# A change to a kernel

A Trainium2 kernel in raw Bass. Each change is traced through the code before it is run; then its result is given, and at the end why.

## The inputs

From the reference program:

~~~python
kernel_name = 'mk_cond_seq_d4_seqx_r8_96ba7b'
~~~

The reference program's inputs, by name, type and shape:

~~~text
x: float32 [16, 128, 128]
itok_B_0_7: int32 [16]
itok_B_6_14: int32 [16]
condB_theta: float32 [16]
condB_phi: float32 [16]
itok_B_0_15: int32 [16]
L0_cond_Wi: float32 [8, 128, 512]
L0_cond_bi: float32 [8, 512]
L0_cond_Wo: float32 [8, 512, 128]
L0_cond_bo: float32 [8, 128]
L0_cond_gamma: float32 [8, 128]
L0_cond_beta: float32 [8, 128]
L1_cond_ln_g: float32 [128]
L1_cond_ln_b: float32 [128]
L1_cond_subj_emb: float32 [32, 64]
L1_cond_hyp_w1: float32 [64, 128]
L1_cond_hyp_b1: float32 [128]
L1_cond_hyp_w2: float32 [128, 128]
L1_cond_hyp_b2: float32 [128]
L1_cond_sty_w1: float32 [128, 64]
L1_cond_sty_b1: float32 [64]
L1_cond_sty_w2: float32 [64, 256]
L1_cond_sty_b2: float32 [256]
L1_cond_router_w: float32 [128, 8]
L1_cond_exp_w1: float32 [8, 128, 512]
L1_cond_exp_b1: float32 [8, 512]
L1_cond_exp_w2: float32 [8, 512, 128]
L1_cond_exp_b2: float32 [8, 128]
L3_cond_down_W: float32 [32, 128]
L3_cond_down_b: float32 [32]
L3_cond_up_W: float32 [128, 32]
L3_cond_up_b: float32 [128]
L3_cond_expert_W: float32 [16, 32, 32]
L3_cond_expert_b: float32 [16, 32]
L3_cond_domain_emb: float32 [16, 32]
L3_cond_ln_gamma: float32 [128]
L3_cond_ln_beta: float32 [128]
~~~

## The kernel

This version passes the check below. Parts that the changes do not touch are left out, as marked.

~~~python
from contextlib import ExitStack
import concourse.bass as bass
from concourse import mybir
F32 = mybir.dt.float32
BF16 = mybir.dt.bfloat16
I32 = mybir.dt.int32
U32 = mybir.dt.uint32
ALU = mybir.AluOpType
ACT = mybir.ActivationFunctionType
AX = mybir.AxisListType
P = 128
ROUND = 12582912.0
TWO_PI_HI = 6.28125
TWO_PI_LO = 0.0019353071795864769
PI = 3.1415925
FAR = 1.0e6
def small_layout(sizes):
    at, cols = {}, 0
    for name, width in sizes:
        at[name] = (cols, width)
        cols += width
    return at, cols
def conditional_layers_kernel(nc, x, ids3, l0_wi, l0_wo, l0_rows, small_in, exp_w1, exp_w2, exp_b2,
                              l3_w, l3_rows, out, small_sizes, subjects):
    NB, S, D = x.shape
# ... lines 26 to 28 left out
    NS = subjects
    SE, SH, SM = (at[name][1] for name in ("emb", "hyp_w1", "sty_w1"))
    E3, A, _ = l3_w.shape
    FC = FF // P
    GS = 4
    NG = NB // GS
    GW = GS * D
    TOPK = 2
    NROW = NB * S
    BLOCKS = (TOPK * NROW + E1 * (P - 1)) // P
    KT = TOPK * NB
    ACT_HOTS = 12
    WARM_BLOCKS, WARM_L3 = 3, 10
    W0_SLOTS = 6
    WARM_START = 4
    LOOPS = 3
    RING, AHEAD = 8, 7
    EARLY = 2
    LAG = 2
    assert S == P and D == P and GW == 512 and FC * P == 512
    h_dram = nc.dram_tensor("h_rows", (NROW, D), F32, kind="Internal").ap()
    y_dram = nc.dram_tensor("expert_rows", (TOPK * NROW, D), F32, kind="Internal").ap()
    with ExitStack() as ctx:
        def sb(name, shape, dt=F32):
            return ctx.enter_context(nc.sbuf_tensor(name, shape, dt))
        def sem(name):
            return ctx.enter_context(nc.semaphore(name))
        bank = [ctx.enter_context(nc.psum_tensor(f"bank{i}", [P, 512], F32)) for i in range(8)]
# ... lines 57 to 62 left out
        col_i = sb("col_i", [P, P], I32)
        col_f = sb("col_f", [P, P])
        col_bf = sb("col_bf", [P, P], BF16)
        part_i = sb("part_i", [P, 1], I32)
        part_f = sb("part_f", [P, 1])
# ... lines 68 to 84 left out
        S_SIGN = col["sign"]
# ... lines 86 to 134 left out
        blk = sb("blk", [P, E1])
        blk_end = sb("blk_end", [P, E1])
        blk_start = sb("blk_start", [P, E1])
        slot_e = sb("slot_e", [P, TOPK, E1, NB])
        slot = sb("slot", [P, KT])
        blk_of = sb("blk_of", [P, KT])
        in_blk = sb("in_blk", [P, KT])
        hot_in = sb("hot_in", [P, KT, P], BF16)
        hot_blk = sb("hot_blk", [P, KT, 2, BLOCKS], BF16)
        hot_tmp = sb("hot_tmp", [P, KT, BLOCKS], BF16)
        minus_in_blk = sb("minus_in_blk", [P, ACT_HOTS])
        hot_off = sb("hot_off", [P, ACT_HOTS, P])
        blk_of_bf = sb("blk_of_bf", [P, KT], BF16)
        dest = sb("dest", [P, BLOCKS])
        wrap = sb("wrap", [P, BLOCKS])
        src_f = sb("src_f", [P, BLOCKS])
        pad = sb("pad", [P, BLOCKS])
        src_i = sb("src_i", [P, BLOCKS], I32)
        dest_i = sb("dest_i", [P, BLOCKS], I32)
        exp_cmp = sb("exp_cmp", [1, BLOCKS, E1])
        exp_f = sb("exp_f", [1, BLOCKS])
        exp_i = sb("exp_i", [1, BLOCKS], I32)
        soft = sb("soft", [P, NB, 8])
        soft_in = sb("soft_in", [P, NB, 8])
# ... lines 159 to 167 left out
        def of_rows0(size):
            first = taken[0]
            taken[0] += size
            assert taken[0] <= NB * 3 * D
            return flat0[:, first:first + size]
# ... lines 173 to 207 left out
        l_w1 = sem("l_w1")
# ... lines 209 to 222 left out
        vc = sem("vc")
# ... lines 224 to 250 left out
        a_hot = sem("a_hot")
        v_hot = sem("v_hot")
        g_hot = sem("g_hot")
        p_inv = sem("p_inv")
        v_idx = sem("v_idx")
        v_exp = sem("v_exp")
        g_w3 = sem("g_w3")
        p_m3 = sem("p_m3")
# ... lines 259 to 287 left out
            def __init__(self, eng, s):
                self.eng, self.s, self.n = eng, s, 0
            def do(self, ins):
                self.n += 1
                return ins.then_inc(self.s, 1)
            def settle(self):
                self.eng.wait_ge(self.s, self.n)
# ... lines 295 to 303 left out
        def _(sp):
            sp.dma_start(ids[:].rearrange("p k b -> p (k b)"), row(ids3).to_broadcast([NS, 3 * NB])).then_inc(l_ids, 16)
            sp.wait_ge(l_ids, 16)
            for b in range(NB):
# ... lines 308 to 315 left out
                sp.dma_start(rows0[:, b].rearrange("p i d -> p (i d)"),
                             l0_rows[bass.ds(e, 1)].rearrange("o i d -> o (i d)").to_broadcast([P, 3 * D]))\
                    .then_inc(l_rows0[b // GS], 16)
            sp.wait_ge(v_ids, 1)
# ... lines 320 to 322 left out
            for i in range(E1):
                sp.dma_start(w1[:, i, :], exp_w1[i]).then_inc(l_w1, 16)
                sp.dma_start(w2[:, i], exp_w2[i].rearrange("(c p) d -> p c d", p=P)).then_inc(l_w1, 16)
            sp.dma_start(b2_tab[:], exp_b2.rearrange("(o e) d -> o e d", o=1).to_broadcast([P, E1, D]))\
                .then_inc(l_w1, 16)
            sp.wait_ge(v_pro, 7)
# ... lines 329 to 343 left out
        def _(pool):
# ... lines 345 to 358 left out
            pool.wait_ge(k_pool, 10)
            g_.affine_select(out=behind[:], in_=behind[:], compare_op=ALU.is_ge, fill=0.0, base=0,
                             pattern=[[-1, P]], channel_multiplier=1).then_inc(k_pool, 1)
            g_.memset(scan_mask[:, :, 0:1], 0.0).then_inc(k_pool, 1)
# ... lines 363 to 366 left out
            def add_bo(g):
                pool.wait_ge(l_x[g], 16)
                pool.wait_ge(l_rows0[g], 16 * GS)
                if g >= 2:
                    pool.wait_ge(p_sum, g - 1)
                bs = slice(GS * g, GS * (g + 1))
                g_.tensor_tensor(x_bo[:, g % 2], x_sb[:, bs, :], rows0[:, bs, 0, :], ALU.add).then_inc(g_xbo, 1)
            turn = [0]
            def power(kind):
                turn[0] += 1
                pool.wait_ge(v_var, turn[0])
                g_.tensor_tensor(rstd[:, kind, :], veps[:, kind, :], minus_half[:, 0:GS], ALU.pow)\
                    .then_inc(g_rstd, 1)
            def scale_shift(g):
                pool.wait_ge(v_z0, g + 1)
                bs = slice(GS * g, GS * (g + 1))
                ch.do(g_.tensor_tensor(zg[:, g % 2], z0[:, g % 2], rows0[:, bs, 1, :], ALU.mult))
                ch.settle()
                g_.tensor_tensor(x1[:, bs, :], zg[:, g % 2], rows0[:, bs, 2, :], ALU.add).then_inc(g_x1, 1)
# ... lines 386 to 395 left out
            pool.wait_ge(v_ids, 1)
            over_a = lambda v: v[0:A, :].rearrange("p (b o) -> p b o", o=1).to_broadcast([A, NB, A])
            ch.do(g_.tensor_tensor(w3v[:], w3[:], over_a(valid), ALU.mult))
            ch.do(g_.tensor_tensor(eye3[:], eye3[:], over_a(invalid), ALU.mult))
# ... lines 400 to 402 left out
            pool.wait_ge(v_tmp, 1)
            g_.tensor_tensor(hot_blk[:, :, 1, :], hot_tmp[:],
                             col_bf[:, 1:KT + 1].rearrange("p (j o) -> p j o", o=1).to_broadcast([P, KT, BLOCKS]),
                             ALU.mult).then_inc(g_hot, 1)
            pool.wait_ge(v_idx, 1)
            for i in range(2):
                pool.wait_ge(st_h[i], 16 * NG // 2)
            def gather(n):
                if n >= RING:
                    pool.wait_ge(p_gT, n - RING + 1)
                g_.indirect_dma_start(got[:, n % RING, :], None, h_dram,
                                      bass.IndirectOffsetOnAxis(ap=src_i[:, n:n + 1], axis=0))\
                    .then_inc(gat[n % RING], 16)
            def scatter(n):
                if n == 0:
                    pool.wait_ge(v_idx, 2)
                pool.wait_ge(v_y, n + 1)
                g_.indirect_dma_start(y_dram, bass.IndirectOffsetOnAxis(ap=dest_i[:, n:n + 1], axis=0),
                                      y_blk[:, n % 4, :], None,
                                      bounds_check=TOPK * NROW - 1, oob_is_err=False)\
                    .then_inc(sca[n % 4], 16)
# ... lines 424 to 429 left out
            def power3(g):
                pool.wait_ge(v_var3, g + 1)
                g_.tensor_tensor(rs3[:, g % 2, :], ve3[:, g % 2, :], minus_half[:, 0:GS], ALU.pow)\
                    .then_inc(g_rstd3, 1)
            def shift3(g):
                if g == 1:
                    pool.wait_ge(v_zg3, 1)
                else:
                    pool.wait_ge(a_z3, g + 1)
                    ch.do(g_.tensor_tensor(zg3[:, g % 2], z3[:, g % 2],
                                           g3.rearrange("p (o d) -> p o d", o=1).to_broadcast([P, GS, D]), ALU.mult))
                    ch.settle()
                if g >= 2:
                    pool.wait_ge(s_out[g % 2], 16 * (g // 2))
                g_.tensor_tensor(o3[:, g % 2], zg3[:, g % 2],
                                 be3.rearrange("p (o d) -> p o d", o=1).to_broadcast([P, GS, D]), ALU.add)\
                    .then_inc(g_o3, 1)
            pool.wait_ge(l_rows3, 16)
# ... lines 448 to 453 left out
        def _(act):
            a_ = nc.scalar
            def store_rows(g):
                act.wait_ge(p_rt, g + 1)
                if g >= 2:
                    act.wait_ge(st_h[g % 2], 16 * (g // 2))
                a_.activation(h_row[:, g % 2], bank[7][:], ACT.Copy).then_inc(a_hrow, 1)
                act.wait_ge(a_hrow, g + 1)
                act.dma_start(h_dram.rearrange("(t p) d -> p t d", p=P)[:, GS * g:GS * (g + 1), :], h_row[:, g % 2])\
                    .then_inc(st_h[g % 2], 16)
            def load_x(g):
                act.dma_start(x_sb[:, GS * g:GS * (g + 1), :],
                              x[GS * g:GS * (g + 1)].rearrange("b s d -> s b d")).then_inc(l_x[g], 16)
# ... lines 467 to 470 left out
            def evac_xT(g):
                act.wait_ge(p_xT, g + 1)
                if g >= 2:
                    act.wait_ge(p_up, GS * (g - 1))
                a_.activation(xT[:, g % 2, :], bank[0][:], ACT.Copy).then_inc(a_xT, 1)
            def film_h(g):
                act.wait_ge(v_film, g + 1)
                if g >= 2:
                    act.wait_ge(p_rt, g - 1)
                for k in range(GS):
                    a_.activation(hT[:, g % 2, k * P:(k + 1) * P], bank[5][:, k * P:(k + 1) * P],
                                  ACT.Identity, bias=film[:, g % 2, 1, k:k + 1],
                                  scale=film[:, g % 2, 0, k:k + 1]).then_inc(a_hT, 1)
# ... lines 484 to 487 left out
            for b in range(NB):
# ... lines 489 to 496 left out
                g, k = divmod(b, GS)
                if k == 1 and g + 1 < NG:
                    evac_xT(g + 1)
                if k == 2 and g + 2 < NG:
                    load_x(g + 2)
                if b == GS + 3:
                    act.dma_start(rows3[:].rearrange("p i d -> p (i d)"),
                                  row(l3_rows.rearrange("i d -> (i d)")).to_broadcast([P, 3 * D]))\
                        .then_inc(l_rows3, 16)
                if b == GS + 3:
# ... lines 507 to 509 left out
                    a_.activation(g_ln[:], g_exp[:], ACT.Ln, bias=1.0).then_inc(a_soft, 1)
                if k == 0 and g >= 3:
                    film_h(g - 3)
                if k == 2 and g >= 3:
                    store_rows(g - 3)
            act.wait_ge(v_arg, 1)
# ... lines 516 to 519 left out
            act.wait_ge(v_min, 1)
            for j in range(ACT_HOTS):
                last = a_.activation(hot_off[:, j, :], col_f[:], ACT.Abs, bias=minus_in_blk[:, j:j + 1])
            last.then_inc(a_off, 1)
            act.wait_ge(a_off, 1)
            a_.activation(hot_in[:, KT - ACT_HOTS:KT, :], hot_off[:], ACT.Relu, bias=1.0, scale=-1.0)\
                .then_inc(a_hot, 1)
            for i in range(4):
# ... lines 528 to 531 left out
            def hidden(turn, k):
                n = turn * RING + k
                e = act.value_load(exp_i[0:1, bass.ds(n, 1)], min_val=0, max_val=E1 - 1)
                act.wait_ge(p_u, n + 1)
                if k >= 2:
                    act.wait_ge(p_y, n - 1)
                for c in range(FC):
                    last = a_.activation(hid[:, k % 2, c, :], bank[k % 2][:, c * P:(c + 1) * P], ACT.Relu,
                                         bias=cols[:, bass.ds(e * FC + (R_B1 + c), 1)])
                last.then_inc(a_hid, 1)
            act.wait_ge(v_exp, 1)
            for k in range(RING):
                hidden(0, k)
# ... lines 545 to 554 left out
            def evac_uT(g):
                act.wait_ge(p_uT, g + 1)
                if g >= 2:
                    act.wait_ge(p_res3, g - 1)
                a_.activation(uT[:, g % 2, :], bank[g % 2][:], ACT.Copy).then_inc(a_uT, 1)
            def gelu3(g):
                act.wait_ge(p_dn3, g + 1)
                if g >= 2:
                    act.wait_ge(p_up3, g - 1)
                a_.activation(a3[0:A, g % 2, :], bank[2 + g % 2][0:A, :], ACT.Gelu,
                              bias=cols[0:A, R_DB:R_DB + 1]).then_inc(a_gelu3, 1)
            def norm3(g):
                act.wait_ge(v_nmr3, g + 1)
                if g >= 2:
                    act.wait_ge(g_o3, g - 1)
                for k in range(GS if g < NG - 1 else GS // 2):
                    last = a_.activation(z3[:, g % 2, k, :], bank[4 + g][:, k * P:(k + 1) * P], ACT.Identity,
                                         bias=nmr3[:, g % 2, k:k + 1], scale=rs3[:, g % 2, k:k + 1])
                last.then_inc(a_z3, 1)
# ... lines 574 to 582 left out
        def _(pe):
            t_ = nc.tensor
            def mm(out_, lhsT, rhs, start=True, stop=True):
                return t_.matmul(out_, lhsT, rhs, start=start, stop=stop)
            def x_transposes(g):
                pe.wait_ge(l_x[g], 16)
                if g >= 1:
                    pe.wait_ge(a_xT, g)
                for k in range(GS):
                    last = t_.transpose(bank[0][:, k * P:(k + 1) * P], x_sb[:, GS * g + k, :], ident[:])
                last.then_inc(p_xT, 1)
            def keep_warm(n, rhs):
                for _ in range(n):
                    mm(bank[6][:, 0:rhs.shape[1]], ident[:], rhs).then_inc(p_warm, 1)
# ... lines 597 to 613 left out
                    mm(q_ga, sw2[:, 0:D], hyp_d[:])
                    mm(q_be, sw2[:, D:2 * D], hyp_d[:]).then_inc(p_pro, 1)
                    mm(q_c3[0:A], b3, pick_l3_valid[:], stop=False)
                    mm(q_c3[0:A], e3, pick_l3[:], start=False).then_inc(p_pro, 1)
            def up(b):
                pe.wait_ge(a_xT, b // GS + 1)
                pe.wait_ge(l_w0[b % W0_SLOTS], 32 * (b // W0_SLOTS + 1))
                if b >= 2:
                    pe.wait_ge(a_gelu, b - 1)
                for c in range(FC):
                    last = mm(bank[1 + b % 2][:, c * P:(c + 1) * P], wi[:, b % W0_SLOTS, c * P:(c + 1) * P],
                              xT[:, (b // GS) % 2, (b % GS) * P:(b % GS + 1) * P])
                last.then_inc(p_up, 1)
            def down(b):
                g, k = divmod(b, GS)
                pe.wait_ge(a_gelu, b + 1)
                if k == 0 and g >= 2:
                    pe.wait_ge(v_z0, g - 1)
                for c in range(FC):
                    last = mm(bank[3 + g % 2][:, k * P:(k + 1) * P], act0[:, b % 2, c, :], wo[:, b % W0_SLOTS, c, :],
                              start=(k == 0 and c == 0), stop=False)
                last.then_inc(p_down, 1)
                if k == GS - 1:
                    pe.wait_ge(g_xbo, g + 1)
                    mm(bank[3 + g % 2][:], ident[:], x_bo[:, g % 2].rearrange("p k d -> p (k d)"), start=False)\
                        .then_inc(p_sum, 1)
            def z_transposes(g):
                if g >= 1:
                    pe.wait_ge(a_hT, GS * g)
                else:
                    pe.wait_ge(v_pro, 6)
                for k in range(GS):
                    pe.wait_ge(v_z1, GS * g + k + 1)
                    last = t_.transpose(bank[5][:, k * P:(k + 1) * P], z1[:, g % 2, k, :], ident[:])
                last.then_inc(p_zT, 1)
            def route(g):
                if g >= 1:
                    pe.wait_ge(a_hrow, g)
                    pe.wait_ge(v_top, g)
                else:
                    pe.wait_ge(v_pro, 6)
                for k in range(GS):
                    pe.wait_ge(a_hT, GS * g + k + 1)
                    last = mm(bank[6][:, k * E1:(k + 1) * E1], hT[:, g % 2, k * P:(k + 1) * P], rw)
                last.then_inc(p_logit, 1)
                for k in range(GS):
                    last = t_.transpose(bank[7][:, k * P:(k + 1) * P], hT[:, g % 2, k * P:(k + 1) * P], ident[:])
                last.then_inc(p_rt, 1)
            hypernetwork(0)
            keep_warm(WARM_START, ident[:])
            for b in range(NB):
                g, k = divmod(b, GS)
                if k == 1 and g + 1 < NG:
                    x_transposes(g + 1)
                up(b)
                if b < 4:
                    hypernetwork(b + 1)
                if b >= 1:
                    down(b - 1)
                if k == 1 and g >= 3:
                    route(g - 3)
                if k == 1 and g >= 2:
                    z_transposes(g - 2)
            down(NB - 1)
            def l3_matrix(b):
                last = mm(bank[1 + b // GS][0:A, (b % GS) * D:(b % GS + 1) * D], w3v[:, b, :], uwT)
                if b % GS == GS - 1:
                    last.then_inc(p_m3, 1)
            pe.wait_ge(v_pro, 6)
            pe.wait_ge(a_xT, NG)
            pe.wait_ge(l_rows3, 16)
            mm(q_bias3, c3[:], uwT, stop=False)
            mm(q_bias3, ones_row[:], ub, start=False).then_inc(p_pro, 1)
            route(NG - 3)
            z_transposes(NG - 2)
            route(NG - 2)
            z_transposes(NG - 1)
            pe.wait_ge(g_w3, 1)
            pe.wait_ge(v_z0, NG)
            for b in range(NB // 4):
                l3_matrix(b)
            route(NG - 1)
            pe.wait_ge(v_top, NG)
            mm(bank[6][:, 128:256], behind[:], both[:].rearrange("p e t -> p (e t)"))
            mm(bank[6][:, 256:384], ones_bf[:], both[:].rearrange("p e t -> p (e t)")).then_inc(p_rank, 1)
            for b in range(NB // 4, NB):
                l3_matrix(b)
            pe.wait_ge(v_hot, 1)
            pe.wait_ge(g_hot, 1)
            pe.wait_ge(v_pro, 7)
            for j in range(KT):
                if j == KT - ACT_HOTS:
                    pe.wait_ge(a_hot, 1)
                if j % 4 == 0 and j < KT - ACT_HOTS:
                    pe.wait_ge(v_hot, j // 4 + 2)
                last = mm(bank[5][:, 0:2 * BLOCKS], hot_in[:, j, :],
                          hot_blk[:, j].rearrange("p a n -> p (a n)"), start=(j == 0), stop=(j == KT - 1))
            last.then_inc(p_inv, 1)
            pe.wait_ge(l_w1, 16 * (2 * E1 + 1))
            keep_warm(WARM_BLOCKS, w1[:, 0, :])
            pe.wait_ge(a_m3, 4)
            pe.wait_ge(v_idx, 1)
            pe.wait_ge(a_hrow, NG)
            def rows_T(turn, k):
                pe.wait_ge(gat[k % RING], 16 * (turn + (k // RING + 1)))
                if k >= 2:
                    pe.wait_ge(v_gT, turn * RING + (k - 1))
                t_.transpose(bank[6 + k % 2][:, 0:P], got[:, k % RING, :], ident[:]).then_inc(p_gT, 1)
            def blk_up(turn, k):
                n = turn * RING + k
                pe.wait_ge(v_gT, n + 1)
                pe.wait_ge(v_w1, n + 1)
                if k >= 2:
                    pe.wait_ge(a_hid, n - 1)
                for c in range(FC):
                    last = mm(bank[k % 2][:, c * P:(c + 1) * P], w1_now[:, k % 2, c * P:(c + 1) * P],
                              gotT[:, k % 2, :])
                last.then_inc(p_u, 1)
            def blk_down(turn, k, e):
                n = turn * RING + k
                pe.wait_ge(a_hid, n + 1)
                if k >= 2:
                    pe.wait_ge(v_y, n - 1)
                for c in range(FC):
                    last = mm(bank[4 + k % 2][:, 0:D], hid[:, k % 2, c, :],
                              w2[:, bass.ds(e, 1), c, :].rearrange("p o d -> p (o d)"),
                              start=(c == 0), stop=(c == FC - 1))
                last.then_inc(p_y, 1)
            def blk_step(turn, k):
                if k >= LAG + EARLY:
                    e = pe.value_load(exp_i[0:1, bass.ds(turn * RING + (k - LAG), 1)], min_val=0, max_val=E1 - 1)
                if k < BLOCKS:
                    blk_up(turn, k)
                if k + 1 < BLOCKS:
                    rows_T(turn, k + 1)
                if 1 <= k <= EARLY:
                    blk_down(0, k - 1, pe.value_load(exp_i[0:1, k - 1:k], min_val=0, max_val=E1 - 1))
                elif k >= LAG + EARLY:
                    blk_down(turn, k - LAG, e)
            rows_T(0, 0)
            for k in range(RING):
                blk_step(0, k)
            with pe.Fori(0, LOOPS) as turn:
                for k in range(RING, 2 * RING):
                    blk_step(turn, k)
            for k in range((LOOPS + 1) * RING, BLOCKS + LAG):
                blk_step(0, k)
            keep_warm(WARM_L3, w1[:, 0, :])
            def l3_T(g):
                pe.wait_ge(v_u3, GS * (g + 1))
                if g >= 2:
                    pe.wait_ge(a_uT, g - 1)
                for k in range(GS):
                    last = t_.transpose(bank[g % 2][:, k * P:(k + 1) * P], u_b[:, g % 2, k, :], ident[:])
                last.then_inc(p_uT, 1)
            def l3_down(g):
                pe.wait_ge(a_uT, g + 1)
                if g >= 2:
                    pe.wait_ge(a_gelu3, g - 1)
                for k in range(GS):
                    last = mm(bank[2 + g % 2][0:A, k * P:(k + 1) * P], dw_rot[:, GS * g + k, :],
                              uT[:, g % 2, k * P:(k + 1) * P])
                last.then_inc(p_dn3, 1)
            def l3_residual(g):
                for k in range(GS):
                    ks = slice(k * P, (k + 1) * P)
                    last = mm(bank[4 + g][:, ks], uT[:, g % 2, ks], rot[:, GS * g + k, :],
                              start=(k == 0), stop=False)
                last.then_inc(p_res3, 1)
            def l3_up(g):
                pe.wait_ge(a_gelu3, g + 1)
                for k in range(GS):
                    ks = slice(k * P, (k + 1) * P)
                    last = mm(bank[4 + g][:, ks], a3[:, g % 2, ks], m3[:, GS * g + k, :], start=False,
                              stop=(k == GS - 1))
                last.then_inc(p_up3, 1)
            pe.wait_ge(l_m3, 16)
            pe.wait_ge(v_y, BLOCKS)
            pe.wait_ge(v_rot, NB + 1)
            l3_T(0)
            for g in range(NG):
                l3_down(g)
                l3_residual(g)
                if g + 1 < NG:
                    l3_T(g + 1)
                l3_up(g)
        @block.vector
        def _(dve):
            v_ = nc.vector
            ch = Chain(dve, vc)
            do, settle = ch.do, ch.settle
            dve.wait_ge(k_pool, 4)
            v_.tensor_copy(col_f[:], col_i[:]).then_inc(k_dve, 1)
            v_.tensor_copy(col_bf[:], col_i[:]).then_inc(k_dve, 1)
            v_.tensor_copy(part_f[:], part_i[:]).then_inc(k_dve, 1)
            dve.wait_ge(l_ids, 16)
            do(v_.tensor_copy(ids_f[:], ids[:]))
            settle()
            dve.wait_ge(k_dve, 3)
            do(v_.tensor_scalar(id3_clip[:], ids_f[:, 2, :], 0.0, float(E3 - 1), ALU.max, ALU.min))
            do(v_.tensor_scalar(invalid[:], ids_f[:, 2, :], 0.0, None, ALU.is_ge))
            do(v_.tensor_scalar(pick_subj[:], ids_f[:, 1, :], part_f[0:NS, 0:1], None, ALU.is_equal))
            do(v_.tensor_scalar(pick_l3_valid[:], ids_f[0:E3, 2, :], part_f[0:E3, 0:1], None, ALU.is_equal))
            settle()
            do(v_.tensor_copy(id3_clip_i[:], id3_clip[0:1, :]))
            do(v_.tensor_scalar(pick_l3[:], id3_clip[0:E3, :], part_f[0:E3, 0:1], None, ALU.is_equal))
            do(v_.scalar_tensor_tensor(out=valid[:], in0=ids_f[:, 2, :], scalar=float(E3), in1=invalid[:],
                                       op0=ALU.is_lt, op1=ALU.mult))
            settle()
            v_.tensor_scalar(invalid[:], valid[:], -1.0, 1.0, ALU.mult, ALU.add).then_inc(v_ids, 1)
            dve.wait_ge(l_small, 16)
            do(v_.tensor_copy(arg[:, 0, :], angle))
            do(v_.tensor_scalar(arg[:, 1, :], angle, 1.5707963267948966, None, ALU.add))
            settle()
            do(v_.tensor_scalar(turns[:], arg[:], 0.15915494309189535, ROUND, ALU.mult, ALU.add))
            settle()
            do(v_.tensor_scalar(turns[:], turns[:], -ROUND, None, ALU.add))
            settle()
            do(v_.scalar_tensor_tensor(out=arg[:], in0=turns[:], scalar=-TWO_PI_HI, in1=arg[:],
# ... lines 833 to 836 left out
            settle()
            v_.tensor_scalar(arg[:], arg[:], PI, -PI, ALU.min, ALU.max).then_inc(v_arg, 1)
            dve.wait_ge(p_pro, 1)
            v_.tensor_copy(hyp_a[:], q_se[0:SE]).then_inc(v_pro, 1)
            dve.wait_ge(p_pro, 2)
            v_.tensor_scalar(hyp_b[:], q_h1, cols[:, R_H1:R_H1 + 1], 0.0, ALU.add, ALU.max).then_inc(v_pro, 1)
            dve.wait_ge(p_pro, 3)
            v_.tensor_scalar(hyp_c[:], q_h2, cols[:, R_H2:R_H2 + 1], None, ALU.add).then_inc(v_pro, 1)
            dve.wait_ge(p_pro, 4)
            v_.tensor_scalar(hyp_d[:], q_s1[0:SM], cols[0:SM, R_S1:R_S1 + 1], 0.0, ALU.add, ALU.max)\
                .then_inc(v_pro, 1)
            dve.wait_ge(p_pro, 5)
            do(v_.tensor_scalar(g_pre[:], q_ga, cols[:, R_S2:R_S2 + 1], None, ALU.add))
            v_.tensor_scalar(film_b[:], q_be, cols[:, R_S2 + 1:R_S2 + 2], None, ALU.add).then_inc(v_pro, 1)
            settle()
            v_.scalar_tensor_tensor(out=g_abs[:], in0=g_pre[:], scalar=-1.0, in1=g_pre[:],
# ... lines 853 to 858 left out
            def film_gain():
                dve.wait_ge(a_soft, 1)
                do(v_.tensor_tensor(film_g[:], g_pos[:], g_ln[:], ALU.add))
                settle()
            def stats(kind, src):
                for k in range(GS):
                    do(v_.bn_stats(st[:, kind, k, :], src(k)))
                settle()
                for k in range(GS):
                    do(v_.bn_aggr(mv[:, kind, k, :], st[:, kind, k, :]))
                settle()
            def l0_stats(g):
                dve.wait_ge(p_sum, g + 1)
                stats(0, lambda k: bank[3 + g % 2][:, k * P:(k + 1) * P])
                v_.tensor_scalar(veps[:, 0, :], mv[:, 0, :, 1], 1e-12, None, ALU.add).then_inc(v_var, 1)
            turns_of_power = [(0, 0), (1, 0)]
            for g in range(1, NG):
                turns_of_power += [(0, g), (2, g - 1), (1, g)]
            turns_of_power.append((2, NG - 1))
            def normalise(dst, src, kind, g):
                dve.wait_ge(g_rstd, turns_of_power.index((kind, g)) + 1)
                return [v_.tensor_scalar(dst[:, k, :], src(k), mv[:, kind, k, 0:1], rstd[:, kind, k:k + 1],
                                         ALU.subtract, ALU.mult) for k in range(GS)]
            def l0_norm(g):
                if g >= 2:
                    dve.wait_ge(g_x1, g - 1)
                normalise(z0[:, g % 2], lambda k: bank[3 + g % 2][:, k * P:(k + 1) * P], 0, g)[-1].then_inc(v_z0, 1)
            def l1_stats(g):
                dve.wait_ge(g_x1, g + 1)
                stats(1, lambda k: x1[:, GS * g + k, :])
                v_.tensor_scalar(veps[:, 1, :], mv[:, 1, :, 1], 1e-5, None, ALU.add).then_inc(v_var, 1)
            def l1_norm(g):
                if g >= 2:
                    dve.wait_ge(p_zT, g - 1)
                for ins in normalise(z1[:, g % 2], lambda k: x1[:, GS * g + k, :], 1, g):
                    ins.then_inc(v_z1, 1)
            g_col, b_col = cols[:, R_LG:R_LG + 1], cols[:, R_LB:R_LB + 1]
            def row_stats(g):
                dve.wait_ge(p_zT, g + 1)
                stats(2, lambda k: bank[5][:, k * P:(k + 1) * P])
                v_.tensor_scalar(veps[:, 2, :], mv[:, 2, :, 1], g_sq[:], 1e-8, ALU.mult, ALU.add)\
                    .then_inc(v_var, 1)
                if g >= 2:
                    dve.wait_ge(a_hT, GS * (g - 1))
                f = film[:, g % 2]
                do(v_.tensor_scalar(f[:, 2, :], mv[:, 2, :, 0], g_col, b_col, ALU.mult, ALU.add))
                settle()
                do(v_.tensor_scalar(f[:, 3, :], f[:, 2, :], -1.0, b_col, ALU.mult, ALU.add))
            def film_factors(g):
                dve.wait_ge(g_rstd, turns_of_power.index((2, g)) + 1)
                bs = slice(GS * g, GS * (g + 1))
                f = film[:, g % 2]
                do(v_.tensor_tensor(f[:, 4, :], rstd[:, 2, :], film_g[:, bs], ALU.mult))
                settle()
                do(v_.tensor_scalar(f[:, 0, :], f[:, 4, :], g_col, None, ALU.mult))
                do(v_.tensor_tensor(f[:, 5, :], f[:, 4, :], f[:, 3, :], ALU.mult))
                settle()
                v_.tensor_tensor(f[:, 1, :], f[:, 5, :], film_b[:, bs], ALU.add).then_inc(v_film, 1)
            def top2(g):
                dve.wait_ge(p_logit, g + 1)
                ts = slice(GS * g, GS * (g + 1))
                for k in range(GS):
                    do(v_.max(top_v[:, GS * g + k, :], bank[6][:, k * E1:(k + 1) * E1]))
                settle()
                for k in range(GS):
                    do(v_.max_index(top_i[:, k, :], top_v[:, GS * g + k, :], bank[6][:, k * E1:(k + 1) * E1]))
                settle()
                for c in range(TOPK):
                    do(v_.tensor_tensor(pick[:, c, :, ts],
                                        col_f[:, 0:E1].rearrange("p (e o) -> p e o", o=1).to_broadcast([P, E1, GS]),
                                        top_i[:, :, c].rearrange("p (o t) -> p o t", o=1).to_broadcast([P, E1, GS]),
                                        ALU.is_equal))
                settle()
                v_.tensor_tensor(both[:, :, ts], pick[:, 0, :, ts], pick[:, 1, :, ts], ALU.add).then_inc(v_top, 1)
            for g in range(NG):
                l0_stats(g)
                if g >= 1:
                    l1_norm(g - 1)
                l0_norm(g)
                if g >= 1:
                    row_stats(g - 1)
                if g == 1:
                    film_gain()
                if g >= 2:
                    top2(g - 2)
                if g >= 1:
                    film_factors(g - 1)
                l1_stats(g)
            l1_norm(NG - 1)
            row_stats(NG - 1)
            film_factors(NG - 1)
            top2(NG - 2)
            dve.wait_ge(p_pro, 7)
            v_.tensor_copy(bias3[:], q_bias3).then_inc(v_pro, 1)
            top2(NG - 1)
            dve.wait_ge(p_rank, 1)
            flat = lambda t: t[:].rearrange("p e t -> p (e t)")
            do(v_.tensor_tensor_scan(flat(run), flat(scan_mask), bank[6][:, 256:384], 0.0, ALU.mult, ALU.add))
            settle()
            do(v_.tensor_scalar(blk[:], run[:, :, NB - 1], float(P - 1) - (P - 1) / 2, 1.0 / P, ALU.add, ALU.mult))
            do(v_.tensor_tensor(flat(pos), flat(run), bank[6][:, 128:256], ALU.add))
            settle()
            do(v_.tensor_scalar(blk[:], blk[:], ROUND, -ROUND, ALU.add, ALU.add))
            settle()
            do(v_.tensor_tensor_scan(blk_end[:], scan_mask[:, :, 1], blk[:], 0.0, ALU.mult, ALU.add))
            settle()
            do(v_.tensor_tensor(blk_start[:], blk_end[:], blk[:], ALU.subtract))
            settle()
            do(v_.scalar_tensor_tensor(out=pos[:], in0=blk_start[:].rearrange("p (e o) -> p e o", o=1)
                                       .to_broadcast([P, E1, NB]), scalar=float(P), in1=pos[:],
                                       op0=ALU.mult, op1=ALU.add))
            settle()
            do(v_.tensor_tensor(slot_e[:].rearrange("p k e t -> p k (e t)"),
                                pick[:].rearrange("p k e t -> p k (e t)"),
                                pos[:].rearrange("p (o e) t -> p o (e t)", o=1).to_broadcast([P, TOPK, E1 * NB]),
                                ALU.mult))
            settle()
            do(v_.tensor_reduce(slot[:].rearrange("p (k t) -> p k t", k=TOPK),
                                slot_e[:].rearrange("p k e t -> p k t e"), AX.X, ALU.add))
            settle()
            do(v_.tensor_scalar(blk_of[:], slot[:], -(P - 1) / 2, 1.0 / P, ALU.add, ALU.mult))
            settle()
            do(v_.tensor_scalar(blk_of[:], blk_of[:], ROUND, -ROUND, ALU.add, ALU.add))
            settle()
            do(v_.scalar_tensor_tensor(out=in_blk[:], in0=blk_of[:], scalar=-float(P), in1=slot[:],
                                       op0=ALU.mult, op1=ALU.add))
            do(v_.tensor_copy(blk_of_bf[:], blk_of[:]))
            settle()
            v_.tensor_scalar(minus_in_blk[:], in_blk[:, KT - ACT_HOTS:KT], -1.0, None, ALU.mult).then_inc(v_min, 1)
            settle()
            v_.tensor_tensor(hot_tmp[:], col_bf[:, 0:BLOCKS].rearrange("p (o n) -> p o n", o=1)
                                .to_broadcast([P, KT, BLOCKS]),
                                blk_of_bf[:].rearrange("p (j o) -> p j o", o=1).to_broadcast([P, KT, BLOCKS]),
                                ALU.is_equal).then_inc(v_tmp, 1)
            dve.wait_ge(v_tmp, 1)
            v_.tensor_scalar(hot_blk[:, :, 0, :], hot_tmp[:], part_f[:], None, ALU.mult).then_inc(v_hot, 1)
            for j in range(KT - ACT_HOTS):
                last = v_.tensor_scalar(hot_in[:, j, :], col_bf[:], in_blk[:, j:j + 1], None, ALU.is_equal)
                if j % 4 == 3:
                    last.then_inc(v_hot, 1)
            do(v_.tensor_tensor(exp_cmp[:], col_f[0:1, 0:BLOCKS].rearrange("p (n o) -> p n o", o=1)
                                .to_broadcast([1, BLOCKS, E1]),
                                blk_end[0:1, :].rearrange("p (o e) -> p o e", o=1).to_broadcast([1, BLOCKS, E1]),
                                ALU.is_ge))
            settle()
            do(v_.tensor_reduce(exp_f[:], exp_cmp[:], AX.X, ALU.add))
            settle()
            v_.tensor_scalar(exp_i[:], exp_f[:], float(E1 - 1), None, ALU.min).then_inc(v_exp, 1)
            dve.wait_ge(p_inv, 1)
            do(v_.tensor_copy(wrap[:], bank[5][:, 0:BLOCKS]))
            settle()
            do(v_.scalar_tensor_tensor(out=dest[:], in0=bank[5][:, BLOCKS:2 * BLOCKS], scalar=float(P),
                                       in1=wrap[:], op0=ALU.mult, op1=ALU.add))
            settle()
            do(v_.tensor_scalar(wrap[:], dest[:], float(NROW + P), -float(NROW), ALU.is_ge, ALU.mult))
            do(v_.tensor_scalar(pad[:], dest[:], float(P), FAR, ALU.is_lt, ALU.mult))
            settle()
            do(v_.scalar_tensor_tensor(out=src_f[:], in0=dest[:], scalar=-float(P), in1=wrap[:],
                                       op0=ALU.add, op1=ALU.add))
            settle()
            v_.tensor_scalar(src_i[:], src_f[:], 0.0, None, ALU.max).then_inc(v_idx, 1)
            v_.scalar_tensor_tensor(out=dest_i[:], in0=dest[:], scalar=-float(P), in1=pad[:],
                                    op0=ALU.add, op1=ALU.add).then_inc(v_idx, 1)
            v_.tensor_tensor(soft_in[:], top_v[:], top_v[:, :, 0:1].to_broadcast([P, NB, 8]), ALU.subtract)\
                .then_inc(v_smax, 1)
            def gate_values():
                dve.wait_ge(a_sexp, 1)
                do(v_.tensor_reduce(soft_s[:, 0, :], soft[:], AX.X, ALU.add))
                settle()
                do(v_.reciprocal(soft_s[:, 1, :], soft_s[:, 0, :]))
                settle()
                do(v_.tensor_tensor(soft[:], soft[:], soft_s[:, 1, :].rearrange("p (t o) -> p t o", o=1)
                                    .to_broadcast([P, NB, 8]), ALU.mult))
                settle()
                do(v_.tensor_tensor(soft_s[:, 2, :], soft[:, :, 0], soft[:, :, 1], ALU.add))
                settle()
                do(v_.reciprocal(soft_s[:, 3, :], soft_s[:, 2, :]))
                settle()
                for c in range(TOPK):
                    last = v_.tensor_tensor(gates[:, c, :], soft[:, :, c], soft_s[:, 3, :], ALU.mult)
                    if c == 0:
                        do(last)
                last.then_inc(v_gate, 1)
            swapped = lambda ap: ap.rearrange("p (q j) -> p q j", j=2)[:, :, ::-1]
            paired = lambda ap: ap.rearrange("p (q j) -> p q j", j=2)
            def rotation(b):
                dve.wait_ge(v_rot, b + 1)
                v_.tensor_scalar(rot_diag, ident[:], rot_same[:, b:b + 1], None, ALU.mult).then_inc(v_diag, 1)
                dve.wait_ge(v_diag, b + 1)
                v_.scalar_tensor_tensor(out=paired(rot[:, b, :]), in0=swapped(ident[:]),
                                        scalar=rot_swap[:, b:b + 1], in1=paired(rot_diag),
                                        op0=ALU.mult, op1=ALU.add).then_inc(v_rot, 1)
            def rotation_factors():
                dve.wait_ge(a_trig, 1)
                do(v_.tensor_copy(rot_same[:], trig[:, 1, :]))
                v_.tensor_scalar(rot_swap[:], trig[:, 0, :], small[:, S_SIGN:S_SIGN + 1], None, ALU.mult)\
                    .then_inc(v_rot, 1)
                settle()
                dve.wait_ge(v_rot, 1)
            def down_rotated(step):
                over_b = lambda t: t.rearrange("p (o a) -> p o a", o=1).to_broadcast([P, NB, A])
                over_a_ = lambda t: t[:].rearrange("p (b o) -> p b o", o=1).to_broadcast([P, NB, A])
                if step == 0:
                    do(v_.tensor_tensor(dw_rot, over_b(dwT), over_a_(rot_same), ALU.mult))
                if step == 1:
                    do(v_.tensor_tensor(dw_tmp, over_b(dwT_sw), over_a_(rot_swap), ALU.mult))
                if step == 2:
                    settle()
                    do(v_.tensor_tensor(dw_rot, dw_rot, dw_tmp, ALU.add))
            expert = {}
            def load_expert(n):
                expert[n] = dve.value_load(exp_i[0:1, n:n + 1], min_val=0, max_val=E1 - 1)
            def rows_T(n):
                dve.wait_ge(p_gT, n + 1)
                if n >= 2:
                    dve.wait_ge(p_u, n - 1)
                v_.tensor_copy(gotT[:, n % 2, :], bank[6 + n % 2][:, 0:P]).then_inc(v_gT, 1)
            def stage_w1(n):
                if n >= 2:
                    dve.wait_ge(p_u, n - 1)
                v_.tensor_copy(w1_now[:, n % 2, :], w1[:, bass.ds(expert[n], 1), :].rearrange("p o f -> p (o f)"))\
                    .then_inc(v_w1, 1)
            def add_b2(n):
                dve.wait_ge(p_y, n + 1)
                if n >= 4:
                    dve.wait_ge(sca[n % 4], 16 * (n // 4))
                v_.tensor_tensor(y_blk[:, n % 4, :], bank[4 + n % 2][:, 0:D],
                                 b2_tab[:, bass.ds(expert.pop(n), 1), :].rearrange("p o d -> p (o d)"), ALU.add)\
                    .then_inc(v_y, 1)
            dve.wait_ge(l_w1, 16 * (2 * E1 + 1))
            load_expert(0)
            load_expert(1)
            gate_values()
            stage_w1(0)
            rows_T(0)
            for k in range(BLOCKS + LAG):
                if k + 1 < BLOCKS:
                    stage_w1(k + 1)
                    rows_T(k + 1)
                if k + 2 < BLOCKS:
                    load_expert(k + 2)
                if 1 <= k <= EARLY:
                    add_b2(k - 1)
                elif k >= LAG + EARLY:
                    add_b2(k - LAG)
                if k == 3:
                    rotation_factors()
                elif 4 <= k < 7:
                    down_rotated(k - 4)
                elif RING <= k < RING + NB:
                    rotation(k - RING)
            def combine(g):
                dve.wait_ge(l_y[g], 32)
                for k in range(GS):
                    t = GS * g + k
                    do(v_.scalar_tensor_tensor(out=u_a[:, g % 2, k, :], in0=y_in[:, g, 0, k, :],
                                               scalar=gates[:, 0, t:t + 1], in1=x1[:, t, :],
                                               op0=ALU.mult, op1=ALU.add))
                settle()
                if g >= 2:
                    dve.wait_ge(p_uT, g - 1)
                for k in range(GS):
                    t = GS * g + k
                    v_.scalar_tensor_tensor(out=u_b[:, g % 2, k, :], in0=y_in[:, g, 1, k, :],
                                            scalar=gates[:, 1, t:t + 1], in1=u_a[:, g % 2, k, :],
                                            op0=ALU.mult, op1=ALU.add).then_inc(v_u3, 1)
            def stats3(g):
                dve.wait_ge(p_up3, g + 1)
                for k in range(GS):
                    do(v_.bn_stats(st3[:, k, :], bank[4 + g][:, k * P:(k + 1) * P]))
                settle()
                for k in range(GS):
                    do(v_.bn_aggr(mv3[:, g % 2, k, :], st3[:, k, :]))
                settle()
                v_.tensor_scalar(ve3[:, g % 2, :], mv3[:, g % 2, :, 1], 1e-5, None, ALU.add).then_inc(v_var3, 1)
            def shift_of_norm3(g):
                dve.wait_ge(g_rstd3, g + 1)
                if g >= 2:
                    dve.wait_ge(a_z3, g - 1)
                v_.scalar_tensor_tensor(out=nmr3[:, g % 2, :], in0=mv3[:, g % 2, :, 0], scalar=-1.0,
                                        in1=rs3[:, g % 2, :], op0=ALU.mult, op1=ALU.mult).then_inc(v_nmr3, 1)
            def scale3():
                g = 1
                dve.wait_ge(a_z3, g + 1)
                v_.tensor_tensor(zg3[:, g % 2], z3[:, g % 2],
                                 g3.rearrange("p (o d) -> p o d", o=1).to_broadcast([P, GS, D]), ALU.mult)\
                    .then_inc(v_zg3, 1)
            def last_scale_shift():
                g = NG - 1
                over_k = lambda v: v.rearrange("p (o d) -> p o d", o=1).to_broadcast([P, GS, D])
                dve.wait_ge(g_o3, g - 1)
                dve.wait_ge(a_z3, g + 1)
                for k in range(GS // 2, GS):
                    do(v_.tensor_scalar(z3[:, g % 2, k, :], bank[4 + g][:, k * P:(k + 1) * P],
                                        rs3[:, g % 2, k:k + 1], nmr3[:, g % 2, k:k + 1], ALU.mult, ALU.add))
                settle()
                do(v_.tensor_tensor(zg3[:, g % 2], z3[:, g % 2], over_k(g3), ALU.mult))
                settle()
                dve.wait_ge(s_out[g % 2], 16 * (g // 2))
                v_.tensor_tensor(o3[:, g % 2], zg3[:, g % 2], over_k(be3), ALU.add).then_inc(v_o3, 1)
            dve.wait_ge(l_rows3, 16)
            dve.wait_ge(v_gate, 1)
            combine(0)
            combine(1)
            combine(2)
            stats3(0)
            combine(3)
            shift_of_norm3(0)
            for g in range(1, NG):
                stats3(g)
                if g == 2:
                    scale3()
                shift_of_norm3(g)
            last_scale_shift()
def kernel(**inputs):
    import numpy as _np
    import concourse.bacc as _bacc
    from concourse import mybir as _mybir
    from concourse.bass_utils import run_bass_kernel_spmd as _run
    a = {name: _np.asarray(v) for name, v in inputs.items()}
    nb, _, d = a["x"].shape
    def columns(v):
        v = v.reshape(-1, min(v.shape[-1], P))
        return _np.pad(v.T, ((0, P - v.shape[1]), (0, 0)))
    def down(m):
        return _np.pad(m, ((0, P - m.shape[0]), (0, 0)))
# ... lines 1185 to 1187 left out
    small = [
        ("angle", _np.tile(_np.stack([th, th, ph, ph]), (d // 4, 1))),
        ("sign", _np.tile(_np.array([[-1.0], [1.0]], _np.float32), (d // 2, 1))),
# ... lines 1191 to 1226 left out
    for name, v in laid_out:
        v = _np.ascontiguousarray(v)
        arrays[f"in_{name}"] = v
        args.append(nc.dram_tensor(f"in_{name}", v.shape, _mybir.dt.from_np(v.dtype), kind="ExternalInput").ap())
    args.append(nc.dram_tensor("out_dram", a["x"].shape, _mybir.dt.float32, kind="ExternalOutput").ap())
# ... lines 1232 to 1236 left out
~~~

## The check

Each version is built for the chip and then run in the instruction-level simulator with its race detector on. The run must end, and the outputs must be finite and agree with the reference within bounds. A version can fail by a data race, a semaphore race, a deadlock, NaN or inf, wrong values, a read of memory that it has not written, or a refusal by the build. The simulator fills memory that was never written with NaN and refuses most reads of bytes that still belong to an earlier tile.

## Change 1, to the kernel above

~~~diff
--- before.py
+++ after.py
@@ -701,19 +701,21 @@
             pe.wait_ge(v_hot, 1)
             pe.wait_ge(g_hot, 1)
             pe.wait_ge(v_pro, 7)
-            for j in range(KT):
-                if j == KT - ACT_HOTS:
+            order = list(range(KT - ACT_HOTS, KT)) + list(range(KT - ACT_HOTS))
+            for j in order:
+                if j == order[0]:
                     pe.wait_ge(a_hot, 1)
                 if j % 4 == 0 and j < KT - ACT_HOTS:
                     pe.wait_ge(v_hot, j // 4 + 2)
                 last = mm(bank[5][:, 0:2 * BLOCKS], hot_in[:, j, :],
-                          hot_blk[:, j].rearrange("p a n -> p (a n)"), start=(j == 0), stop=(j == KT - 1))
+                          hot_blk[:, j].rearrange("p a n -> p (a n)"), start=(j == order[0]), stop=(j == order[-1]))
             last.then_inc(p_inv, 1)
             pe.wait_ge(l_w1, 16 * (2 * E1 + 1))
             keep_warm(WARM_BLOCKS, w1[:, 0, :])
             pe.wait_ge(a_m3, 4)
             pe.wait_ge(v_idx, 1)
             pe.wait_ge(a_hrow, NG)
+            pe.wait_ge(v_exp, 1)
             def rows_T(turn, k):
                 pe.wait_ge(gat[k % RING], 16 * (turn + (k // RING + 1)))
                 if k >= 2:
@@ -996,6 +998,21 @@
                 last = v_.tensor_scalar(hot_in[:, j, :], col_bf[:], in_blk[:, j:j + 1], None, ALU.is_equal)
                 if j % 4 == 3:
                     last.then_inc(v_hot, 1)
+            dve.wait_ge(p_inv, 1)
+            do(v_.tensor_copy(wrap[:], bank[5][:, 0:BLOCKS]))
+            settle()
+            do(v_.scalar_tensor_tensor(out=dest[:], in0=bank[5][:, BLOCKS:2 * BLOCKS], scalar=float(P),
+                                       in1=wrap[:], op0=ALU.mult, op1=ALU.add))
+            settle()
+            do(v_.tensor_scalar(wrap[:], dest[:], float(NROW + P), -float(NROW), ALU.is_ge, ALU.mult))
+            do(v_.tensor_scalar(pad[:], dest[:], float(P), FAR, ALU.is_lt, ALU.mult))
+            settle()
+            do(v_.scalar_tensor_tensor(out=src_f[:], in0=dest[:], scalar=-float(P), in1=wrap[:],
+                                       op0=ALU.add, op1=ALU.add))
+            settle()
+            v_.tensor_scalar(src_i[:], src_f[:], 0.0, None, ALU.max).then_inc(v_idx, 1)
+            v_.scalar_tensor_tensor(out=dest_i[:], in0=dest[:], scalar=-float(P), in1=pad[:],
+                                    op0=ALU.add, op1=ALU.add).then_inc(v_idx, 1)
             do(v_.tensor_tensor(exp_cmp[:], col_f[0:1, 0:BLOCKS].rearrange("p (n o) -> p n o", o=1)
                                 .to_broadcast([1, BLOCKS, E1]),
                                 blk_end[0:1, :].rearrange("p (o e) -> p o e", o=1).to_broadcast([1, BLOCKS, E1]),
@@ -1004,21 +1021,6 @@
             do(v_.tensor_reduce(exp_f[:], exp_cmp[:], AX.X, ALU.add))
             settle()
             v_.tensor_scalar(exp_i[:], exp_f[:], float(E1 - 1), None, ALU.min).then_inc(v_exp, 1)
-            dve.wait_ge(p_inv, 1)
-            do(v_.tensor_copy(wrap[:], bank[5][:, 0:BLOCKS]))
-            settle()
-            do(v_.scalar_tensor_tensor(out=dest[:], in0=bank[5][:, BLOCKS:2 * BLOCKS], scalar=float(P),
-                                       in1=wrap[:], op0=ALU.mult, op1=ALU.add))
-            settle()
-            do(v_.tensor_scalar(wrap[:], dest[:], float(NROW + P), -float(NROW), ALU.is_ge, ALU.mult))
-            do(v_.tensor_scalar(pad[:], dest[:], float(P), FAR, ALU.is_lt, ALU.mult))
-            settle()
-            do(v_.scalar_tensor_tensor(out=src_f[:], in0=dest[:], scalar=-float(P), in1=wrap[:],
-                                       op0=ALU.add, op1=ALU.add))
-            settle()
-            v_.tensor_scalar(src_i[:], src_f[:], 0.0, None, ALU.max).then_inc(v_idx, 1)
-            v_.scalar_tensor_tensor(out=dest_i[:], in0=dest[:], scalar=-float(P), in1=pad[:],
-                                    op0=ALU.add, op1=ALU.add).then_inc(v_idx, 1)
             v_.tensor_tensor(soft_in[:], top_v[:], top_v[:, :, 0:1].to_broadcast([P, NB, 8]), ALU.subtract)\
                 .then_inc(v_smax, 1)
             def gate_values():
~~~

### Trace

1. The hunks.
 - PE: the inversion matmuls run over `order` = the last ACT_HOTS values of j first, then the rest. `a_hot` is waited at `order[0]`, and start/stop follow `order`. It touches bank[5], hot_in, hot_blk, v_hot and p_inv.
 - PE: `pe.wait_ge(v_exp, 1)` is added after the `a_hrow` wait.
 - DVE: the block from `dve.wait_ge(p_inv, 1)` to the `dest_i` write moves ahead of the exp_cmp/exp_f/exp_i block. It touches bank[5], wrap, dest, pad, src_f, src_i, dest_i, p_inv, vc and v_idx.
 - DVE: the block's old place is emptied, so `exp_i` is now followed directly by `soft_in`.

2. Sizes. `pe.wait_ge(a_m3, 4)` with one p_m3 per four b gives NB=16 and NG=4. So KT=32 and KT-ACT_HOTS=20. Columns 128:256 of bank[6] hold E1*NB, so E1=8. BLOCKS=(4096+1016)//128=39. `order` is 20..31, then 0..19, which is all 32 values once each.

3. Are the operands ready for each matmul?
 - At j=20, `a_hot` >= 1 covers hot_in[:, 20:32]. hot_blk row 0 is covered by `v_hot` >= 1 and row 1 by `g_hot` >= 1, both waited before the loop.
 - At j=0 the wait is v_hot >= 2, met by the increment at DVE j=3. At j=8 it is 4, met at j=11. At j=16 it is 6, met at j=19.
 - DVE gives v_hot 1+5=6 in all, so every threshold is reachable and each one covers its four slices.

4. Does the accumulation group stay correct? start is set only at j=20, which clears the bank's bits as the Trainium skill's PSUM page describes. The other 31 matmuls add, and stop falls on j=19. `last.then_inc(p_inv, 1)` sits on that final matmul. The terms are one-hot times small integers, so reordering does not change the sums. The z transposes, earlier users of bank[5], are followed by row_stats and film reads, all ahead of the routing that leads to v_hot. This place is sound.

5. Can the moved p_inv wait close a cycle? p_inv needs a_hot, g_hot, v_hot=6 and v_pro=7.
 - a_hot needs v_min, which is issued earlier on DVE. The ACT wait on v_exp comes after a_hot.
 - g_hot needs v_tmp, also earlier on DVE.
 - The new PE wait on v_exp follows p_inv in PE order, and DVE's path from p_inv to v_exp needs nothing further from PE.
 No cycle appears in the printed lines. ACT lines 528-531 are left out, but they follow a_hot.

6. Is the moved block itself settled? wrap, dest, wrap/pad and src_f each have a `settle()` between producer and consumer, exactly as in the old text. src_i and dest_i carry v_idx 1 and 2. Pool gathers wait v_idx 1 and scatters wait 2. Those edges still hold.

7. Who reads exp_i, and what orders each reader after its write, whose only increment is `v_exp`?
 - ACT `value_load` follows `act.wait_ge(v_exp, 1)`.
 - PE formerly leaned on `v_idx`, which was incremented later on DVE. That no longer implies exp_i, and the added `pe.wait_ge(v_exp, 1)` closes it.
 - DVE itself reads it in `load_expert`: `dve.value_load(exp_i[0:1, n:n + 1], ...)`, first called as `load_expert(0)`.

8. The DVE reader in the old text: the exp_i write was followed by the p_inv wait and several `do(...)`/`settle()` pairs. Those waited on completions of later instructions in the same in-order engine, so exp_i had landed.
 In the new text the sequence is: exp_f reduce, `settle()`, the exp_i write with v_exp, the `soft_in` write with v_smax, `dve.wait_ge(l_w1, 16 * (2 * E1 + 1))`, `load_expert(0)`, `load_expert(1)`. With E1=8 the l_w1 threshold is 272. It comes from SP weight DMAs that do not depend on exp_i. The settle precedes the exp_i write, and the next one is inside `gate_values()`, after both loads. No DVE wait on v_exp exists in the printed lines.

9. Does queue order close it? The register load feeds the sequencer, and the exp_i write runs on the datapath. The Trainium skill's PSUM page says a sequencer waits only for earlier instructions to be dispatched, not completed. Its VectorE page adds that the DRAIN does not make a same-engine read-after-write safe. One instruction (`soft_in`) lies between, but it is no wait for a register read. Nothing orders the write of exp_i[0:1, 0:2] before its loads.

10. Weighing: the reordered accumulation and the wait counts hold, and no deadlock is seen. The open edge is exp_i, written on DVE and loaded by the DVE sequencer, and it is missing on every schedule. A stale or unwritten value could also be met, but the unordered pair itself is what the race detector should report first. The forecast is a data race on exp_i.

Verdict before the run: it fails with a data race (chance of passing: 10 in 100).

### Result

The version failed with a data race.

~~~text
RaceCondition: Single-core race (core 0)
READ(exp_i) without proper synchronization with prior op WRITE(exp_i) which is DVE instruction #285, but this READ is only synchronized with DVE instructions through #284.
Prior Instruction I-4971 : DVE TensorScalarPtr wait:S[vc]>=194 out=[dt.int32@exp_i_set:[[39, 1], [1, 39]]] in=[dt.float32@exp_f_set:[[39, 1], [1, 39]], 7] op0=AluOpType.min reverse0=False op1=AluOpType.bypass reverse1=False apply_transpose=False is_tensor_scalar_addr=False is_scalar_tensor_tensor=False is_tensor_tensor_scan=False negate_second_output=False  update:S[v_exp]++1
Current Instruction I-4975 : DVE TensorLoad wait:S[l_w1]>=272 out=[R[DVE_tmp_load_exp_i_4974]] in=[dt.int32@exp_i_set:[[39, 1], [1, 1]]] 
~~~

## Trying a fix

Steps 7 to 9 found this fault. DVE #285, I-4971, is the `exp_i` write that raises `v_exp`; I-4975 is the first load of `load_expert(0)`, waiting only for `l_w1` >= 272, synchronized through #284. A DVE wait for `v_exp` >= 1 before both loads supplies the edge and keeps the new order.

~~~diff
--- before.py
+++ after.py
@@ -1089,4 +1089,5 @@
                     .then_inc(v_y, 1)
             dve.wait_ge(l_w1, 16 * (2 * E1 + 1))
+            dve.wait_ge(v_exp, 1)
             load_expert(0)
             load_expert(1)
~~~

The wait counts the only increment of `v_exp`, attached to the `exp_i` write, so both first loads and every later `load_expert` follow that write. The write stands earlier in the same queue, so the wait adds no cycle. PE and ACT already wait for `v_exp`. The remaining risk is another ordering, in left-out lines or around the moved block, that leaned on the old position and that this first race hid. Chance of passing: 90 in 100.

The patched version passed the check.

The run confirms that the added wait clears the reported race and that no check fails with all of the change's hunks together; none was tested alone, and the patched version was not run on a chip. The patch cures the fault by waiting for the write's own increment. It gives up only the overlap of the first two loads with that write, and no part of the change.

## Why change 1 failed

The message applies the deciding rule: standing later in one engine's queue does not order a read after a write, so a wait or an explicit drain must cover the write's completion. Before the change, the `vc` waits of the block that then stood between the write and the loads gave that order, by counting later instructions of the same in-order engine.

Harm on a chip is likely but not run. It rests on taking the load for a sequencer instruction, as step 9 does, which is an inference. One intervening operation was measured as enough between engine instructions, but that measurement does not cover this load.

The trace in hindsight. The forecast was right, and for the real cause. Step 8 decided it and holds: it lists the DVE sequence after the move and finds no wait on `v_exp` before the two loads.

Step 5 passes over ACT lines that are left out; the patched version keeps the change's order of `p_inv` and `v_exp`, and its run settles the deadlock doubt. That run also supports the reordered accumulation of step 4 in the simulator.

To carry over. When a block with semaphore waits is moved from between a write and a later read of the same bytes, a register load included, check whether a wait that covers that write still stands before the read. Do this for every engine that reads the value, the writer's own included.
